# A change to a kernel

A Trainium2 kernel in raw Bass. Each change is traced through the code before it is run; then its result is given, and at the end why.

## The inputs

From the reference program:

~~~python
kernel_name = 'mk_gnn_resnorm_d4_gnn_r64_0a89d3'
~~~

The reference program's inputs, by name, type and shape:

~~~text
x: float32 [100000, 48]
src: int32 [25000]
dst: int32 [25000]
edge_attr_40: float32 [25000, 40]
edge_attr_48: float32 [25000, 48]
edge_weight: float32 [25000]
node_type_119: int32 [100000]
node_vec: float32 [100000]
L0_gnn_eps: float32 [1]
L1_gnn_W: float32 [48, 48]
L1_gnn_b: float32 [48]
L2_gnn_W: float32 [48, 48]
L2_gnn_b: float32 [48]
L3_gnn_W1: float32 [48, 40]
L3_gnn_b1: float32 [48]
L3_gnn_W2: float32 [48, 48]
L3_gnn_b2: float32 [48]
L3_gnn_emb: float32 [119, 32]
L3_gnn_adaptW: float32 [32, 32]
L3_gnn_gamma: float32 [48]
L3_gnn_beta: float32 [48]
~~~

## The kernel

This version passes the check below. Parts that the changes do not touch are left out, as marked.

~~~python
from contextlib import ExitStack, contextmanager
import concourse.bass as bass
from concourse import mybir
P = 128
D = 48
N = 100000
CN = 784
NP = P * CN
E = 25000
CE = 196
EP = P * CE
R = 28
H = 14
NBLK = CE // R
DBLK = CN // R
PER = DBLK // NBLK
XW = 52
RW = 98
A_DIM = 40
Z = 120
G = 32
EPS = 1e-5
SORT_C = 256
SORT_P = EP // SORT_C
SKIP = float(1 << 20)
HALF_NODES = NP // 2
F32 = mybir.dt.float32
I32 = mybir.dt.int32
# ... lines 29 to 31 left out
    def __init__(self, sem, step=1):
        self.sem, self.step, self.n, self.turn = sem, step, 0, 0
    def add(self):
        self.n += self.step
        return self.step
    def up(self, times=1):
        self.n += self.step * times
        return self.now()
    def now(self):
        return self.turn + self.n
def sort_turns():
    now, turns = 0, []
    for m in range(1, 16):
        if m > 8:
            turns.append(now)
            now = (now + 1 + m - 8) % 2
            turns.append(now)
            now = (now + 1) % 2
        now = (now + min(m, 8)) % 2
    return turns, now
@contextmanager
def loop(eng, times, per):
    with eng.Fori(0, times) as i:
        before = {c: c.n for c in per}
        for c, k in per.items():
            c.turn = i * (k * c.step)
        yield i
        for c, k in per.items():
            assert c.n - before[c] == k * c.step, (c.sem, c.n - before[c], k * c.step)
            c.turn = 0
    for c, k in per.items():
        c.n = before[c] + times * k * c.step
def bass_gnn(nc, A, OUT):
    ALU, ACT, X = mybir.AluOpType, mybir.ActivationFunctionType, mybir.AxisListType.X
    ctx = ExitStack()
    with ctx:
        def sb(name, shape, dt=F32):
            return ctx.enter_context(nc.sbuf_tensor(name, shape, dt))
# ... lines 70 to 82 left out
        SRT = dram("sorted_src", [P * SORT_C + 2], I32)
        def blk(table, k, w=D):
            return table.rearrange("(p c) d -> p c d", p=P)[:, bass.ds(k * R, R), 0:w]
        MG = sb("MG", [P, 1 + CE, D])
        M = MG[:, 1:1 + CE, :]
        XS = sb("XS", [P, CE, D])
        GX = sb("GX", [P, CE, D + 2])
        ring = sb("ring", [P, 2, H, RW])
        idx = sb("idx", [P, 2, H], I32)
        sumb = sb("sumb", [P, 2, D * (H + 1)])
        din = sb("din", [P, 2, R * XW])
        du = sb("du", [P, 2, R, D])
        sq = sb("sq", [P, 2, R, D])
# ... lines 96 to 102 left out
        c2s = sb("c2s", [P, 1])
        srs = sb("srs", [P, 2, R])
        deg = sb("deg", [P, CN])
        srcI = sb("srcI", [P, CE], I32)
        dstI = sb("dstI", [P, CE], I32)
        dstS = sb("dstS", [P, CE], I32)
        key = sb("key", [P, CE])
        keyn = sb("keyn", [P, CE])
        cont = sb("cont", [P, CE])
# ... lines 112 to 114 left out
        cnt = sb("cnt", [P, CE])
        put = sb("put", [P, CE], I32)
        zs = sb("zs", [P, CE])
        zd = sb("zd", [P, CE])
        nv = sb("nv", [P, CE])
        dg = sb("dg", [P, CE])
        t0 = sb("t0", [P, CE])
# ... lines 122 to 124 left out
        ident = sb("ident", [P, P])
        identb = sb("identb", [P, P], BF16)
# ... lines 127 to 130 left out
        w2b = sb("w2b", [97, 96])
# ... lines 132 to 139 stand in the diff
        psgn = sb("psgn", [P, 8])
        va = sb("va", [P, SORT_C])
        vb = sb("vb", [P, SORT_C])
        zero1 = sb("zero1", [P, 1])
# ... lines 144 to 147 left out
        gflat = GX[:, :, :].rearrange("p c w -> p (c w)")
# ... lines 149 to 154 left out
        embT = gflat[0:G, 6000:6000 + Z]
        adT = gflat[0:G, 6200:6200 + G]
        dy = gflat[:, 3000:3000 + 2 * R * D].rearrange("p (h c d) -> p h c d", h=2, d=D)
        ohs = du[:, :, :, :].rearrange("p h c d -> p (h c d)")[:, 0:R * Z // 2].bitcast(BF16).rearrange(
            "p (c z) -> p c z", z=Z)
        ohd = sq[:, :, :, :].rearrange("p h c d -> p (h c d)")[:, 0:R * Z // 2].bitcast(BF16).rearrange(
# ... lines 161 to 178 stand in the diff
        psA, psB, psC, psG = ps("psA"), ps("psB"), ps("psC"), ps("psG")
        psO = [ps("psO0"), ps("psO1"), psA, psB]
        S = {n: sem(n) for n in (
# ... lines 182 to 185 left out
            "centered", "squared", "var_ready", "std_ready",
# ... lines 187 to 196 stand in the diff
        @block.sync
        def _(sp):
            consts, edges, ea48 = views("consts", "edges", "ea48")
            for to, of in ((srcI[:, :], A["src"][1:EP + 1]), (dstI[:, :], A["dst"][1:EP + 1]),
                           (t0[:, :].bitcast(I32), A["dst"][2:EP + 2]), (cnt[:, :].bitcast(I32), A["dst"][0:EP]),
                           (ew, A["ew"])):
                sp.dma_start(to, of.rearrange("(p c) -> p c", p=P)).then_inc(edges.sem, edges.add())
# ... lines 204 to 210 stand in the diff
            sp.dma_start(c2e[:, :], A["eps"].broadcast_to([P, 1])).then_inc(consts.sem, consts.add())
            sp.dma_start(M, A["ea48"].rearrange("(p c) d -> p c d", p=P)).then_inc(ea48.sem, ea48.add())
            ld, st = views("ld0", "ld1"), views("st0", "st1")
            xld = views("xa_ld0", "xa_ld1")
            col_ready, = views("col_ready")
# ... lines 216 to 222 left out
            with loop(sp, DBLK // 2 - 1, {xld[0]: 1, xld[1]: 1, st[0]: 1, st[1]: 1, col_ready: 2}) as i:
                for h in range(2):
                    xa_store(h, 2 * i + h)
                for h in range(2):
                    sp.wait_ge(st[h].sem, st[h].now())
                    xa_load(h, 2 * i + 2 + h)
            for h in range(2):
                xa_store(h, DBLK - 2 + h)
# ... lines 231 to 236 stand in the diff
                sp.dma_start(din[:, h, 0:R * w], blk(table, k, w).rearrange("p c d -> p (c d)")).then_inc(ld[h].sem, ld[h].add())
            def store(h, k, tables):
                sp.wait_ge(out_ready.sem, out_ready.up())
                for buf, table in tables:
                    sp.dma_start(blk(table, k), buf[:, h, :, :]).then_inc(st[h].sem, st[h].add())
            def dense(table, w, tables, before=None):
# ... lines 243 to 254 left out
                for h in range(2):
                    sp.wait_ge(st[h].sem, st[h].now())
# ... lines 257 to 280 stand in the diff
            dense(X2, D, [(do, X3), (do, X3C)], scattered)
            dense(X3C, D, [(do, OUT)])
            sp.wait_ge(s_done.sem, s_done.up(2))
        @block.gpsimd
        def _(pool):
# ... lines 286 to 333 left out
            scatter(X2)
# ... lines 335 to 342 stand in the diff
            scatter(OUT)
        @block.scalar
        def _(act):
# ... lines 346 to 375 left out
            def take(h, uses):
                act.wait_ge(fill[h].sem, fill[h].up(H))
                for to, of in uses:
                    nc.scalar.activation(to, of, ACT.Copy).then_inc(own.sem, own.add())
                act.wait_ge(own.sem, own.now())
                act.sem_inc(S["ring_free"], 1)
                act.sem_inc(S["kept"], 1)
# ... lines 383 to 391 left out
            def norm(units, scale=1.0 / D):
                squares(units)
                roots(units, scale)
# ... lines 395 to 406 left out
            def function(of, what=ACT.Sqrt):
# ... lines 408 to 431 stand in the diff
                for q in range(PER // 2):
                    ahead = not (last and q == PER // 2 - 1)
# ... lines 434 to 441 left out
            with loop(act, NBLK - 1, {stage_free: 2, rows_new: 1, centered: PER, var_ready: PER, trans: 4 * PER}) as i:
# ... lines 443 to 466 stand in the diff
                give_back(2 * i + 1, 1)
# ... lines 468 to 505 left out
        def _(pe):
# ... lines 507 to 517 left out
            def product(blocks, weights):
# ... lines 519 to 529 left out
                for k in range(4 * len(blocks)):
# ... lines 531 to 533 left out
                    for j in range(2 if g == 3 else 4):
                        last = T.matmul(psO[g][:, j * 96:(j + 1) * 96], hT[0:97, g % 2, j * P:(j + 1) * P],
                                        weights[:, :], start=True, stop=True)
# ... lines 537 to 543 stand in the diff
            def count_edges(g, start, stop):
                pe.wait_ge(hot.sem, hot.up())
                for c in range(2):
                    last = T.matmul((psA, psB)[c][:, 0:CN // 2], ohp[:, g, :],
                                    ohc[:, g, c * (CN // 2):(c + 1) * (CN // 2)],
                                    start=start, stop=stop, skip_group_check=True)
                last.then_inc(S["counted"], 1)
            for g in range(4):
                count_edges(g, g == 0, False)
            with loop(pe, CE // 4 - 2, {hot: 4}) as i:
                for g in range(4):
# ... lines 555 to 560 stand in the diff
                ld[h].n = 16 * DBLK // 2
# ... lines 562 to 597 stand in the diff
                    last.then_inc(S["mlp_g"], 1)
# ... lines 599 to 604 left out
                    product([(su_rows, None)], weights)
# ... lines 606 to 616 stand in the diff
            products(w2b)
# ... lines 618 to 620 left out
        def _(dve):
            V = nc.vector
            own, = views("dve")
            def one(instruction):
                instruction.then_inc(own.sem, own.add())
                dve.wait_ge(own.sem, own.now())
            def along(t, w=D):
                return t.unsqueeze(2).broadcast_to([P, t.shape[1], w])
# ... lines 629 to 635 left out
            def ask_act():
                dve.sem_inc(S["ask_act"], 1)
                dve.wait_ge(act_done.sem, act_done.up())
            def ask_pe():
                dve.sem_inc(S["ask_pe"], 1)
                dve.wait_ge(pe_done.sem, pe_done.up())
# ... lines 642 to 646 left out
            dve.wait_ge(S["consts"], 16 * 17)
            one(V.tensor_scalar(c2e[:, :], c2e[:, :], 2.0, None, ALU.add))
            one(V.tensor_scalar(rows[:, 0, :], rows[:, 0, :], 0.0, None, ALU.max))
            dve.sem_inc(S["init"], 1)
# ... lines 651 to 657 stand in the diff
                one(V.tensor_copy(to[:, :], psG[0:D + 1, 0:P]))
            def order(key, after, before):
                V.tensor_tensor(end[:, :], key, after, ALU.not_equal).then_inc(own.sem, own.add())
                one(V.tensor_tensor(cont[:, :], key, before, ALU.is_equal))
                V.tensor_scalar(carry[:, 0:1], end[:, CE - 1:CE], -1.0, 1.0, ALU.mult, ALU.add).then_inc(own.sem, own.add())
                one(V.tensor_scalar(pre[:, :], key, key[:, 0:1], cont[:, 0:1], ALU.is_equal, ALU.mult))
                one(V.tensor_scalar(suf[:, :], key, key[:, CE - 1:CE], carry[:, 0:1], ALU.is_equal, ALU.mult))
                flipped(fullT, pre[:, CE - 1:CE])
# ... lines 666 to 669 left out
                dve.sem_inc(S["idx_ready"], 1)
# ... lines 671 to 694 left out
                                    ).then_inc(S["hot"], 1)
# ... lines 696 to 701 stand in the diff
            def scan(h):
                part = slice(h * D * (H + 1), (h + 1) * D * (H + 1))
                return V.tensor_tensor_scan(sums_row[:, part], mask_row, terms_row[:, part], 0.0, ALU.mult, ALU.add)
# ... lines 705 to 717 stand in the diff
                                ).then_inc(own.sem, own.add())
# ... lines 719 to 721 left out
                one(V.tensor_scalar(terms[:, 0, :, 1:H + 1], terms[:, 0, :, 1:H + 1], 0.0, None, ALU.max))
# ... lines 723 to 728 stand in the diff
            def counts(of):
                one(V.tensor_tensor_scan(cnt[:, :], cont[:, :], of, 0.0, ALU.mult, ALU.add))
            def carries(with_counts):
                V.memset(shT[:, 0:1], 0.0).then_inc(own.sem, own.add())
                V.tensor_copy(tail[:, 0:D], M[:, CE - 1, :]).then_inc(own.sem, own.add())
# ... lines 734 to 744 left out
            def norm(units, factor=None, free=False, stores=False, keep=None):
                for h, x, u, out in units:
                    V.tensor_reduce(mu[:, h, :], x, X, ALU.add).then_inc(own.sem, own.add())
                dve.wait_ge(own.sem, own.now())
                for h, x, u, out in units:
                    V.scalar_tensor_tensor(u, along(mu[:, h, :]), -1.0 / D, x, ALU.mult, ALU.add
                                           ).then_inc(S["centered"], 1)
                for h, x, u, out in units:
                    dve.wait_ge(squared.sem, squared.up())
                    if free:
                        dve.sem_inc(S["in_free"], 1)
                    V.tensor_reduce(var[:, h, :], sq[:, h, :, :], X, ALU.add).then_inc(S["var_ready"], 1)
                for h, x, u, out in units:
                    dve.wait_ge(std_ready.sem, std_ready.up())
                    V.reciprocal(srs[:, h, :], std[:, h, :]).then_inc(own.sem, own.add())
                    if keep:
                        V.tensor_copy(keep(h), var[:, h, :]).then_inc(own.sem, own.add())
                dve.wait_ge(own.sem, own.now())
                for h, x, u, out in units:
                    if stores:
                        dve.wait_ge(st[h].sem, st[h].now())
                    if factor is None:
                        V.tensor_tensor(out, u, along(srs[:, h, :]), ALU.mult).then_inc(own.sem, own.add())
                    else:
                        V.scalar_tensor_tensor(out, u, factor, along(srs[:, h, :]), ALU.mult, ALU.mult
                                               ).then_inc(own.sem, own.add())
                dve.wait_ge(own.sem, own.now())
            NORM1, NORM2 = 3, 6
            DU = [du[:, h, :, :] for h in range(2)]
            DO = [do[:, h, :, :] for h in range(2)]
            pair = [(h, DU[h], DU[h], DO[h]) for h in range(2)]
            def wide(h, w):
                return din[:, h, 0:R * w].rearrange("p (c w) -> p c w", w=w)[:, :, 0:D]
            one(V.memset(t0[:, :], 1.0))
# ... lines 779 to 787 stand in the diff
                    norm([(h, wide(h, XW), DU[h], DO[h]) for h in range(2)], factor=c2e[:, 0:1], free=True, stores=True)
                    for h in range(2):
# ... lines 790 to 804 stand in the diff
                    n = 4 if g == 3 else 8
# ... lines 806 to 824 left out
            V.tensor_copy(zbd, zd[:, :]).then_inc(own.sem, own.add())
# ... lines 826 to 829 left out
# ... lines 830 to 839 stand in the diff
                dve.sem_inc(S["hots"], 1)
                for g in range(R // 4):
# ... lines 842 to 864 stand in the diff
            ask_act()
# ... lines 866 to 868 left out
            def update_by_product():
                with loop(dve, NBLK, {own: 2 + 1 + NORM1, mm: 4, mm_used: 4, squared: 1, std_ready: 1}) as i:
# ... lines 871 to 876 left out
# ... lines 877 to 882 stand in the diff
                V.tensor_tensor_scan(M[:, ::-1, f], t0[:, ::-1], M[:, ::-1, f], 0.0, ALU.mult, ALU.add).then_inc(own.sem, own.add())
# ... lines 884 to 891 left out
            with loop(dve, NBLK, {own: 3}) as i:
                cols = bass.ds(i * R, R)
# ... lines 894 to 956 stand in the diff
            with loop(dve, NBLK, {own: 2 * (4 + NORM2), ld[0]: 2, ld[1]: 2, st[0]: 4, st[1]: 4,
                                  squared: PER, std_ready: PER}) as i:
                for q in range(PER // 2):
                    for h in range(2):
                        dve.wait_ge(ld[h].sem, ld[h].up())
# ... lines 962 to 1032 left out
def kernel(**inputs):
# ... lines 1034 to 1039 left out
    def padded(a, rows, width):
        out = np.zeros((rows, width), a.dtype)
        out[:a.shape[0], :a.shape[1]] = a
        return out
# ... lines 1044 to 1057 left out
    psgn = np.ones((P, 8), f32)
    psgn[:, 0] = 1 - 2 * (place & 1)
    for m in range(9, 16):
        now = (place >> (m - 8)) & 1 if m < 15 else 0
        psgn[:, m - 8] = (1 - 2 * now) * (1 - 2 * ((place >> (m - 9)) & 1))
# ... lines 1063 to 1069 stand in the diff
        "ident": np.eye(P, dtype=f32), "identb": np.eye(P).astype(ml_dtypes.bfloat16),
# ... lines 1071 to 1077 stand in the diff
        "eps": f["L0_gnn_eps"][None],
# ... lines 1079 to 1086 left out
~~~

## The check

Each version is built for the chip and then run in the instruction-level simulator with its race detector on. The run must end, and the outputs must be finite and agree with the reference within bounds. A version can fail by a data race, a semaphore race, a deadlock, NaN or inf, wrong values, a read of memory that it has not written, or a refusal by the build. The simulator fills memory that was never written with NaN and refuses most reads of bytes that still belong to an earlier tile.

## Change 1, to the kernel above

~~~diff
--- before.py
+++ after.py
@@ -132,8 +132,7 @@
         wm1 = sb("wm1", [A_DIM, D])
         bm1 = sb("bm1", [D, 1])
         wm2 = sb("wm2", [D + 1, D])
-        embw = sb("embw", [Z, G])
-        eaw = sb("eaw", [Z, G])
+        logit = sb("logit", [Z, 3, Z], BF16)
         rows = sb("rows", [P, 3, D])
         c2e = sb("c2e", [P, 1])
         lneps = sb("lneps", [P, 1])
@@ -161,18 +160,19 @@
             "p (c z) -> p c z", z=Z)
         zbs = du[:, :, :, :].rearrange("p h c d -> p (h c d)")[:, 1700:1700 + CE // 2].bitcast(BF16)
         zbd = du[:, :, :, :].rearrange("p h c d -> p (h c d)")[:, 1800:1800 + CE // 2].bitcast(BF16)
-        pos = din[:, 1, 0:SORT_C].bitcast(I32)
-        ea = din[:, 0, 0:R * A_DIM].rearrange("p (c a) -> p c a", a=A_DIM)
+        pos = gflat[:, 7000:7000 + SORT_C].bitcast(I32)
+        aez = gflat[0:G, 6800:6800 + Z]
+        pair_f = gflat[0:Z, 6400:6400 + Z]
+        part_f = gflat[0:Z, 6600:6600 + Z]
+        dflat = din[:, :, :].rearrange("p h w -> p (h w)")
+        eaT = [dflat[0:A_DIM, k * 512:(k + 1) * 512] for k in (0, 1, 2, 3, 0, 1, 2)]
         doflat = do[:, :, :, :].rearrange("p h c d -> p (h c d)")
-        eaT = doflat[0:A_DIM, 0:512]
         h1T = doflat[0:D + 1, 512:1024]
-        zT = doflat[0:Z, 1024:2048]
-        ejs = [doflat[:, 2048 + 128 * k:2048 + 128 * k + 4 * G].rearrange("p (c g) -> p c g", g=G) for k in range(2)]
-        prod = sq[:, 1, R - 4:R, 0:G]
+        zT = doflat[0:Z, 0:256].bitcast(BF16)
+        prod = sq[:, :, :, :].rearrange("p h c d -> p (h c d)")[:, 1700:1700 + 4 * Z].rearrange("p (c z) -> p c z", z=Z)
         gsum = doflat[:, 2400:2400 + 4 * D].rearrange("p (c d) -> p c d", d=D)
         lg = sb("lg", [P, 4])
         iotaz = sb("iotaz", [P, Z], BF16)
-        cib = sb("cib", [P, R])
         restT = sb("restT", [D + 1, P])
         ew = t1[:, :]
         psT = [ps("psT0"), ps("psT1")]
@@ -187,10 +187,10 @@
             "fill0", "fill1", "ring_free", "kept", "scanned", "xs_free", "sc0", "sc1", "stage_free",
             "rows_ready", "rows_new", "idx_ready", "s_done",
             "h_ready", "trans", "hT_ready", "mm", "mm_used", "ask_act", "act_done", "ask_pe", "pe_done",
-            "mlp_ld", "mlp_free", "hots", "mlp_t", "mlp_a", "mlp_o", "mlp_g", "mlp_used",
+            "mlp_ld0", "mlp_ld1", "mlp_ld2", "mlp_ld3", "mlp_free", "hots", "mlp_t", "mlp_a", "mlp_o", "mlp_g", "mlp_used",
             "rec_ready", "rec_st", "srt_ready", "srt_st", "srt_ld")}
         FROM_DMA = ("consts", "edges", "ea48", "xa_ld0", "xa_ld1", "ld0", "ld1", "st0", "st1",
-                    "fill0", "fill1", "sc0", "sc1", "mlp_ld", "rec_st", "srt_st", "srt_ld")
+                    "fill0", "fill1", "sc0", "sc1", "mlp_ld0", "mlp_ld1", "mlp_ld2", "mlp_ld3", "rec_st", "srt_st", "srt_ld")
         def views(*names):
             return [Count(S[n], 16 if n in FROM_DMA else 1) for n in names]
         block = ctx.enter_context(nc.Block())
@@ -204,7 +204,7 @@
             sp.dma_start(vb[0:SORT_P, :].bitcast(I32), A["src"][1:EP + 1].rearrange("(p c) -> p c", p=SORT_P)).then_inc(edges.sem, edges.add())
             for to, name in ((iota, "iota"), (iotaz[:], "iotaz"), (ident[:], "ident"), (identb[:], "identb"),
                              (w1b[:], "w1b"), (w2b[:], "w2b"), (wm1[:], "wm1"), (bm1[:], "bm1"), (wm2[:], "wm2"),
-                             (embw[:], "emb"), (embT, "embT"), (adT, "adT"), (psgn[:], "psgn")):
+                             (embT, "embT"), (adT, "adT"), (psgn[:], "psgn"), (pos, "pos")):
                 sp.dma_start(to, A[name]).then_inc(consts.sem, consts.add())
             for j, name in enumerate(("b2", "gamma", "beta")):
                 sp.dma_start(rows[:, j, :], A[name].broadcast_to([P, D])).then_inc(consts.sem, consts.add())
@@ -231,6 +231,11 @@
             for h in range(2):
                 sp.wait_ge(st[h].sem, st[h].now())
             sp.sem_inc(S["xa_done"], 1)
+            srt_ready, srt_st, srt_ld = views("srt_ready", "srt_st", "srt_ld")
+            sp.wait_ge(srt_ready.sem, srt_ready.up())
+            sp.dma_start(SRT[1:P * SORT_C + 1].rearrange("(p c) -> p c", p=P), vb[:, :].bitcast(I32)).then_inc(srt_st.sem, srt_st.add())
+            sp.dma_start(SRT[0:1].rearrange("(p c) -> p c", p=1), zero1[0:1, 0:1].bitcast(I32)).then_inc(srt_st.sem, srt_st.add())
+            sp.wait_ge(srt_st.sem, srt_st.now())
             in_free, out_ready = views("in_free", "out_ready")
             def load(h, k, table, w):
                 sp.wait_ge(in_free.sem, in_free.up())
@@ -257,24 +262,21 @@
                 sp.sem_inc(S["short_done"], 1)
             dense(A["xaux"], XW, [(do, X1), (dy, Y1)])
             dense(X1, D, [(do, X2)])
-            mld, mfree = views("mlp_ld", "mlp_free")
-            with loop(sp, NBLK, {mld: 1, mfree: 1}) as i:
-                sp.wait_ge(mfree.sem, mfree.up())
-                sp.dma_start(ea, A["ea40"].rearrange("(p c) a -> p c a", p=P)[:, bass.ds(i * R, R), :]).then_inc(mld.sem, mld.add())
-            sp.dma_start(pos, A["pos"]).then_inc(consts.sem, consts.add())
+            mld, (mfree,) = views("mlp_ld0", "mlp_ld1", "mlp_ld2", "mlp_ld3"), views("mlp_free")
+            with loop(sp, NBLK, {mld[0]: 2, mld[1]: 2, mld[2]: 2, mld[3]: 1, mfree: R // 4}) as i:
+                for g in range(R // 4):
+                    sp.wait_ge(mfree.sem, mfree.up())
+                    sp.dma_start(eaT[g], A["ea40T"][:, bass.ds(i * (R // 4) + g, 1), :].rearrange("a g w -> a (g w)")
+                                 ).then_inc(mld[g % 4].sem, mld[g % 4].add())
             rec_ready, rec_st = views("rec_ready", "rec_st")
             recv = REC.rearrange("(p c) w -> p c w", p=P)
             sp.wait_ge(rec_ready.sem, rec_ready.up())
             sp.dma_start(recv[:, :, D:RW], GX[:, :, :]).then_inc(rec_st.sem, rec_st.add())
+            sp.wait_ge(srt_ready.sem, srt_ready.up())
+            for at, to in ((1, zs), (2, zd), (0, cnt)):
+                sp.dma_start(to[:, :].bitcast(I32), SRT[at:at + EP].rearrange("(p c) -> p c", p=P)).then_inc(srt_ld.sem, srt_ld.add())
             sp.wait_ge(rec_ready.sem, rec_ready.up())
             sp.dma_start(recv[:, :, 0:D], M).then_inc(rec_st.sem, rec_st.add())
-            srt_ready, srt_st, srt_ld = views("srt_ready", "srt_st", "srt_ld")
-            sp.wait_ge(srt_ready.sem, srt_ready.up())
-            sp.dma_start(SRT[1:P * SORT_C + 1].rearrange("(p c) -> p c", p=P), vb[:, :].bitcast(I32)).then_inc(srt_st.sem, srt_st.add())
-            sp.dma_start(SRT[0:1].rearrange("(p c) -> p c", p=1), zero1[0:1, 0:1].bitcast(I32)).then_inc(srt_st.sem, srt_st.add())
-            sp.wait_ge(srt_st.sem, srt_st.now())
-            for at, to in ((1, t0), (2, keyn), (0, cont)):
-                sp.dma_start(to[:, :].bitcast(I32), SRT[at:at + EP].rearrange("(p c) -> p c", p=P)).then_inc(srt_ld.sem, srt_ld.add())
             s_done, = views("s_done")
             def scattered():
                 sp.wait_ge(s_done.sem, s_done.up(2))
@@ -335,8 +337,10 @@
             pool.wait_ge(idx_ready.sem, idx_ready.up())
             gather(X2, D, srcI)
             pool.wait_ge(rec_st.sem, rec_st.up(2))
+            pool.wait_ge(idx_ready.sem, idx_ready.up())
             gather(REC, RW, dstI)
             pool.wait_ge(short_done.sem, short_done.up())
+            pool.wait_ge(idx_ready.sem, idx_ready.up())
             scatter(X3)
             gather(X3, D, dstS)
             pool.wait_ge(short_done.sem, short_done.up())
@@ -408,24 +412,40 @@
                 act.wait_ge(ask.sem, ask.up())
                 nc.scalar.activation(of, of, what).then_inc(S["act_done"], 1)
             pair = [(0, du[:, 0, :, :]), (1, du[:, 1, :, :])]
-            with loop(act, NBLK, {own: 4, fill[0]: H, fill[1]: H}) as i:
-                for h in range(2):
-                    cols = bass.ds((2 * i + h) * H, H)
-                    take(h, [(XS[:, cols, :], ring[:, h, :, 0:D]),
-                             (zs[:, cols], ring[:, h, :, D + 1].bitcast(I32))])
+            xld = views("xa_ld0", "xa_ld1")
+            def source_rows(c, h):
+                cols = bass.ds(c * H, H)
+                take(h, [(XS[:, cols, :], ring[:, h, :, 0:D]),
+                         (zs[:, cols], ring[:, h, :, D + 1].bitcast(I32))])
+            def degrees(k):
+                for h in range(2):
+                    act.wait_ge(xld[h].sem, xld[h].up())
+                    nc.scalar.activation(din[:, h, :].rearrange("p (c w) -> p c w", w=XW)[:, :, D + 3],
+                                         deg[:, bass.ds((k + h) * R, R)], ACT.Copy).then_inc(S["col_ready"], 1)
+            with loop(act, 3, {own: 4, fill[0]: H, fill[1]: H}) as i:
+                for h in range(2):
+                    source_rows(2 * i + h, h)
+            act.wait_ge(S["deg_done"], 1)
+            with loop(act, 3, {own: 4, fill[0]: H, fill[1]: H, xld[0]: 4, xld[1]: 4}) as i:
+                for h in range(2):
+                    degrees(8 * i + 4 * h)
+                    degrees(8 * i + 4 * h + 2)
+                    source_rows(2 * i + 6 + h, h)
+            for h in range(2):
+                degrees(24 + 2 * h)
+                source_rows(12 + h, h)
             function(deg[:, :])
-            with loop(act, NBLK, {own: 8, fill[0]: H, fill[1]: H, xs_free: 2, centered: PER + 1,
-                                  var_ready: PER + 1, ask: 1}) as i:
-                act.wait_ge(xs_free.sem, xs_free.up(2))
-                for h in range(2):
+            with loop(act, NBLK, {own: 8, fill[0]: H, fill[1]: H, xs_free: 2, centered: PER, var_ready: PER}) as i:
+                for h in range(2):
+                    norm(pair, c2s[:, 0:1])
+                    act.wait_ge(xs_free.sem, xs_free.up())
                     cols = bass.ds((2 * i + h) * H, H)
                     take(h, [(XS[:, cols, :], ring[:, h, :, 0:D]),
                              (nv[:, cols], ring[:, h, :, D]),
                              (zd[:, cols], ring[:, h, :, D + 1].bitcast(I32)),
                              (dg[:, cols], ring[:, h, :, D + 3])])
-                for _ in range(PER // 2):
-                    norm(pair, c2s[:, 0:1])
-                function(cib[:, :])
+            function(t0[:, :])
+            with loop(act, NBLK, {centered: 1, var_ready: 1}) as i:
                 norm([(0, su[:, :, :])])
             def short1(i, last=False):
                 to_stage(M, i)
@@ -443,24 +463,20 @@
                 short1(i)
             short1(NBLK - 1, True)
             function(t1[:, :], ACT.Sin)
-            mt, mo = views("mlp_t", "mlp_o")
-            with loop(act, NBLK, {mt: 3 * R // 4, mo: R // 4, fill[0]: H, fill[1]: H, spread: 6, scanned: 2,
-                                  returned: 2}) as i:
+            mt, = views("mlp_t")
+            mfree = S["mlp_free"]
+            with loop(act, NBLK, {mt: 2 * R // 4, fill[0]: H, fill[1]: H, spread: 6, scanned: 2, returned: 2}) as i:
+                def one_hots():
+                    act.wait_ge(mt.sem, mt.up())
+                    nc.scalar.activation(zT, psO[0][0:Z, 0:256].bitcast(BF16), ACT.Copy).then_inc(S["mlp_a"], 1)
                 take_terms(2 * i, 0)
-                def operands():
+                one_hots()
+                for g in range(R // 4):
                     act.wait_ge(mt.sem, mt.up())
-                    nc.scalar.activation(zT, psO[0][0:Z, :].bitcast(BF16), ACT.Copy).then_inc(S["mlp_a"], 1)
-                    act.wait_ge(mt.sem, mt.up())
-                    nc.scalar.activation(eaT, psT[0][0:A_DIM, :], ACT.Copy).then_inc(S["mlp_a"], 1)
-                operands()
-                for g in range(R // 4):
-                    act.wait_ge(mo.sem, mo.up())
-                    nc.scalar.activation(ejs[g % 2], (psB, psC)[g % 2][:, 4 * G:8 * G].rearrange("p (c g) -> p c g", g=G),
-                                         ACT.Copy).then_inc(S["mlp_a"], 1)
-                    act.wait_ge(mt.sem, mt.up())
+                    act.sem_inc(mfree, 1)
                     nc.scalar.activation(h1T[0:D, :], psA[0:D, :], ACT.Silu, bias=bm1[:, 0:1]).then_inc(S["mlp_a"], 1)
                     if g + 1 < R // 4:
-                        operands()
+                        one_hots()
                     if g == 2:
                         give_back(2 * i, 0)
                         take_terms(2 * i + 1, 1)
@@ -537,7 +553,9 @@
                     last.then_inc(S["mm"], 1)
                     if k + 2 < 4 * len(blocks):
                         turn(k + 2)
-            T.matmul(psG[0:Z, 0:G], embT[:, :], adT[:, :], start=True, stop=True).then_inc(S["pe_done"], 1)
+            T.matmul(psG[0:G, 0:Z], adT, embT, start=True, stop=True).then_inc(S["pe_done"], 1)
+            pe.wait_ge(ask.sem, ask.up())
+            T.matmul(psG[0:Z, 0:Z], embT, aez, start=True, stop=True).then_inc(S["pe_done"], 1)
             flip()
             flip()
             pe.sem_inc(S["counted"], 4)
@@ -555,6 +573,11 @@
                     count_edges(g, False, False)
             for g in range(4):
                 count_edges(g, False, g == 3)
+            for n in sort_turns()[0]:
+                pe.wait_ge(ask.sem, ask.up())
+                for h in range(2):
+                    last = T.transpose(psT[0][:, h * P:(h + 1) * P], (vb, va)[n][:, h * P:(h + 1) * P], ident[:, :])
+                last.then_inc(S["pe_done"], 1)
             flip()
             flip_back(0)
             for h in range(2):
@@ -562,36 +585,33 @@
             with loop(pe, NBLK, {ld[0]: PER // 2, ld[1]: PER // 2, hT_ready: 4 * PER, mm_used: 4 * PER}) as i:
                 for _ in range(PER // 2):
                     product([(din[:, h, :], h) for h in range(2)], w1b)
-            hots, mld, ma, mused = views("hots", "mlp_ld", "mlp_a", "mlp_used")
-            with loop(pe, NBLK, {hots: 1, mld: 1, ma: 4 * R // 4, mused: R // 4}) as i:
-                def operands(g):
-                    for k, oh in enumerate((ohs, ohd)):
-                        for j in range(4):
-                            last = T.transpose(psO[0][0:Z, :].bitcast(BF16)[:, (4 * k + j) * P:(4 * k + j + 1) * P],
-                                               oh[:, 4 * g + j, :], identb[:, :])
-                    last.then_inc(S["mlp_t"], 1)
+            hots, ma, mused = views("hots", "mlp_a", "mlp_used")
+            mld = views("mlp_ld0", "mlp_ld1", "mlp_ld2", "mlp_ld3")
+            with loop(pe, NBLK, {hots: 1, mld[0]: 2, mld[1]: 2, mld[2]: 2, mld[3]: 1, ma: 2 * R // 4, mused: R // 4}) as i:
+                def one_hots(g):
                     for j in range(4):
-                        last = T.transpose(psT[0][0:A_DIM, j * P:(j + 1) * P], ea[:, 4 * g + j, :], ident[:, :])
+                        last = T.transpose(psO[0][0:Z, 0:256].bitcast(BF16)[:, j * P:(j + 1) * P],
+                                           ohs[:, 4 * g + j, :], identb[:, :])
                     last.then_inc(S["mlp_t"], 1)
                 pe.wait_ge(hots.sem, hots.up())
-                pe.wait_ge(mld.sem, mld.up())
                 pe.sem_inc(S["pe_turns"], 1)
-                operands(0)
+                one_hots(0)
                 for g in range(R // 4):
                     bank = (psB, psC)[g % 2]
                     pe.wait_ge(ma.sem, ma.up())
                     pe.wait_ge(mused.sem, mused.up())
+                    pe.sem_inc(S["pe_turns"], 1)
                     for j in range(4):
-                        T.matmul(bank[:, j * G:(j + 1) * G], zT[:, j * P:(j + 1) * P], embw[:, :], start=True, stop=True)
-                        last = T.matmul(bank[:, (4 + j) * G:(5 + j) * G], zT[:, (4 + j) * P:(5 + j) * P], eaw[:, :],
-                                        start=True, stop=True)
+                        for part in range(3):
+                            last = T.matmul(bank[:, j * Z:(j + 1) * Z], zT[:, j * P:(j + 1) * P], logit[:, part, :],
+                                            start=part == 0, stop=part == 2)
                     last.then_inc(S["mlp_o"], 1)
+                    pe.wait_ge(mld[g % 4].sem, mld[g % 4].up())
+                    pe.sem_inc(S["pe_turns"], 1)
+                    T.matmul(psA[0:D, :], wm1[:, :], eaT[g], start=True, stop=True).then_inc(S["mlp_t"], 1)
+                    if g + 1 < R // 4:
+                        one_hots(g + 1)
                     pe.wait_ge(ma.sem, ma.up())
-                    pe.sem_inc(S["pe_turns"], 1)
-                    T.matmul(psA[0:D, :], wm1[:, :], eaT, start=True, stop=True).then_inc(S["mlp_t"], 1)
-                    if g + 1 < R // 4:
-                        operands(g + 1)
-                    pe.wait_ge(ma.sem, ma.up(2))
                     for j in range(4):
                         last = T.matmul((psG, psT[1])[g % 2][:, j * D:(j + 1) * D],
                                         h1T[:, j * P:(j + 1) * P], wm2[:, :], start=True, stop=True)
@@ -606,11 +626,6 @@
             products(w1b)
             flip()
             flip_back(1)
-            for n in sort_turns()[0]:
-                pe.wait_ge(ask.sem, ask.up())
-                for h in range(2):
-                    last = T.transpose(psT[0][:, h * P:(h + 1) * P], (vb, va)[n][:, h * P:(h + 1) * P], ident[:, :])
-                last.then_inc(S["pe_done"], 1)
             flip()
             flip()
             flip_back(0)
@@ -651,7 +666,14 @@
             dve.sem_inc(mm_used.sem, mm_used.up(4))
             dve.sem_inc(S["in_free"], 2)
             dve.wait_ge(pe_done.sem, pe_done.up())
-            one(V.tensor_copy(eaw[:, :], psG[0:Z, 0:G]))
+            one(V.tensor_copy(aez, psG[0:G, 0:Z]))
+            ask_pe()
+            one(V.tensor_copy(pair_f, psG[0:Z, 0:Z]))
+            for part in range(3):
+                one(V.tensor_copy(logit[:, part, :], pair_f))
+                if part < 2:
+                    one(V.tensor_copy(part_f, logit[:, part, :]))
+                    one(V.tensor_tensor(pair_f, pair_f, part_f, ALU.subtract))
             def flipped(to, column):
                 one(V.tensor_copy(tail[:, :], column.broadcast_to([P, D + 1])))
                 ask_pe()
@@ -696,6 +718,7 @@
             dve.wait_ge(counted.sem, counted.up(4))
             V.tensor_copy(deg[:, 0:CN // 2], psA[:, 0:CN // 2]).then_inc(own.sem, own.add())
             one(V.tensor_copy(deg[:, CN // 2:CN], psB[:, 0:CN // 2]))
+            dve.sem_inc(S["deg_done"], 1)
             mask_row, terms_row, sums_row = (t.rearrange("p d c -> p (d c)") for t in (
                 mask[:, :, :], terms[:, :, :, :].rearrange("p h d c -> p (h d) c"),
                 sums[:, :, :, :].rearrange("p h d c -> p (h d) c")))
@@ -705,13 +728,51 @@
             def summed(h, parts=3):
                 dve.wait_ge(spread.sem, spread.up(parts))
                 scan(h).then_inc(S["scanned"], 1)
+            one(V.tensor_copy(va[0:SORT_P, :], vb[0:SORT_P, :].bitcast(I32)))
+            one(V.memset(vb[96:P, :], 3.4028234e38))
+            one(V.tensor_scalar(vb[0:SORT_P, :], va[0:SORT_P, :], float(HALF_NODES), float(65536 - HALF_NODES),
+                                ALU.is_ge, ALU.mult))
+            one(V.scalar_tensor_tensor(va[0:SORT_P, :], va[0:SORT_P, :], 256.0, vb[0:SORT_P, :], ALU.add, ALU.add))
+            vi = vb[0:SORT_P, :].bitcast(I32)
+            one(V.tensor_copy(vi, va[0:SORT_P, :]))
+            one(V.tensor_scalar(vi, vi, 15, None, ALU.logical_shift_left))
+            one(V.tensor_tensor(vi, vi, pos[0:SORT_P, :], ALU.bitwise_or))
+            now = [vb, va]
+            def compare(d):
+                lo, hi = (now[0][:, :].rearrange("p (b two d) -> p b two d", two=2, d=d)[:, :, j, :] for j in range(2))
+                a, b = (now[1][:, :].rearrange("p (b two d) -> p b two d", two=2, d=d)[:, :, j, :] for j in range(2))
+                V.tensor_tensor(a, lo, hi, ALU.min).then_inc(own.sem, own.add())
+                one(V.tensor_tensor(b, lo, hi, ALU.max))
+                now.reverse()
+            def turned():
+                dve.sem_inc(S["ask_pe"], 1)
+                dve.wait_ge(pe_done.sem, pe_done.up())
+                one(V.tensor_copy(now[1][:, :], psT[0][:, 0:SORT_C]))
+                now.reverse()
+            def negate(m):
+                v = now[0][:, :].rearrange("p (b two d) -> p b two d", two=2, d=1 << m)[:, :, 1, :]
+                one(V.tensor_scalar(v, v, -1.0, None, ALU.mult))
+            for m in range(1, 16):
+                if m >= 9:
+                    one(V.tensor_scalar(now[0][:, :], now[0][:, :], psgn[:, m - 8:m - 7], None, ALU.mult))
+                elif m == 8:
+                    negate(7)
+                    one(V.tensor_scalar(now[0][:, :], now[0][:, :], psgn[:, 0:1], None, ALU.mult))
+                else:
+                    if m > 1:
+                        negate(m - 1)
+                    negate(m)
+                if m > 8:
+                    turned()
+                    for b in range(m - 9, -1, -1):
+                        compare(1 << b)
+                    turned()
+                for b in range(min(m, 8) - 1, -1, -1):
+                    compare(1 << b)
+            assert now[0] is vb
+            dve.sem_inc(S["srt_ready"], 1)
             dve.wait_ge(S["ea48"], 16)
-            with loop(dve, DBLK // 2, {own: 6, xld[0]: 1, xld[1]: 1, kept: 1, st[0]: 1, st[1]: 1}) as i:
-                for h in range(2):
-                    dve.wait_ge(xld[h].sem, xld[h].up())
-                    V.tensor_copy(din[:, h, :].rearrange("p (c w) -> p c w", w=XW)[:, :, D + 3],
-                                  deg[:, bass.ds((2 * i + h) * R, R)]).then_inc(S["col_ready"], 1)
-                    st[h].n += 16
+            with loop(dve, 2 * NBLK, {own: 6, kept: 1}) as i:
                 dve.wait_ge(kept.sem, kept.up())
                 cols = bass.ds(i * H, H)
                 V.tensor_tensor(terms[:, 0, :, 1:H + 1].rearrange("p d c -> p c d"), M[:, cols, :], XS[:, cols, :], ALU.add
@@ -723,6 +784,9 @@
                 one(scan(0))
                 dve.sem_inc(S["xs_free"], 1)
                 one(V.tensor_copy(M[:, cols, :], sums[:, 0, :, 1:H + 1].rearrange("p d c -> p c d")))
+            for h in range(2):
+                st[h].n = 16 * DBLK // 2
+                dve.wait_ge(st[h].sem, st[h].now())
             one(V.tensor_scalar(deg[:, :], deg[:, :], 1.0, None, ALU.max))
             ask_act()
             one(V.reciprocal(deg[:, :], deg[:, :]))
@@ -779,9 +843,8 @@
             counts(t0[:, :])
             carries(True)
             one(V.scalar_tensor_tensor(c2s[:, :], c2e[:, :], 1.0 / D, c2e[:, :], ALU.mult, ALU.mult))
-            per = {own: 2 * NORM2 + 6 + NORM1, ld[0]: 2, ld[1]: 2, st[0]: 4, st[1]: 4, kept: 2,
-                   squared: PER + 1, std_ready: PER + 1, act_done: 1}
-            with loop(dve, NBLK, per) as i:
+            with loop(dve, NBLK, {own: 2 * NORM2, ld[0]: 2, ld[1]: 2, st[0]: 4, st[1]: 4,
+                                  squared: PER, std_ready: PER}) as i:
                 for q in range(PER // 2):
                     for h in range(2):
                         dve.wait_ge(ld[h].sem, ld[h].up())
@@ -790,15 +853,16 @@
                         V.tensor_tensor(dy[:, h, :, :], DO[h], along(deg[:, bass.ds((PER * i + 2 * q + h) * R, R)]), ALU.mult
                                         ).then_inc(S["out_ready"], 1)
                         st[h].n += 32
-                dve.wait_ge(kept.sem, kept.up(2))
+            dve.wait_ge(kept.sem, kept.up(2 * NBLK))
+            one(V.tensor_scalar(t0[:, :], dg[:, :], 1.0, None, ALU.max))
+            ask_act()
+            one(V.reciprocal(t0[:, :], t0[:, :]))
+            with loop(dve, NBLK, {own: 4 + NORM1, squared: 1, std_ready: 1}) as i:
                 cols = bass.ds(i * R, R)
-                V.tensor_scalar(cib[:, :], dg[:, cols], 1.0, None, ALU.max).then_inc(own.sem, own.add())
                 carried(cols)
-                ask_act()
-                V.reciprocal(cib[:, :], cib[:, :]).then_inc(own.sem, own.add())
                 one(V.scalar_tensor_tensor(su[:, :, :], XS[:, cols, :], c2e[:, 0:1], M[:, cols, :], ALU.mult, ALU.add))
                 norm([(0, su[:, :, :], su[:, :, :], XS[:, cols, :])])
-                one(V.tensor_tensor(M[:, cols, :], XS[:, cols, :], along(cib[:, :]), ALU.mult))
+                one(V.tensor_tensor(M[:, cols, :], XS[:, cols, :], along(t0[:, cols]), ALU.mult))
                 dve.sem_inc(S["rows_new"], 1)
             def taken(h, x):
                 for g in range(4):
@@ -830,10 +894,10 @@
             ask_act()
             one(V.scalar_tensor_tensor(t1[:, :], t1[:, :], 1.0, t0[:, :], ALU.add, ALU.mult))
             one(V.tensor_tensor(t1[:, :], t1[:, :], nv[:, :], ALU.mult))
-            dve.sem_inc(S["mlp_free"], 1)
+            dve.sem_inc(S["mlp_free"], 3)
             dve.sem_inc(S["mlp_used"], 2)
-            ma, mg = views("mlp_a", "mlp_g")
-            with loop(dve, NBLK, {own: 2 + 4 * R // 4, ma: 4 * R // 4, mg: R // 4, spread: 6}) as i:
+            mo, mg = views("mlp_o", "mlp_g")
+            with loop(dve, NBLK, {own: 2 + 4 * R // 4, mo: R // 4, mg: R // 4, spread: 6}) as i:
                 cols = bass.ds(i * R, R)
                 V.tensor_tensor(ohs, down(iotaz[:, :]), along(zbs[:, cols], Z), ALU.is_equal).then_inc(own.sem, own.add())
                 one(V.tensor_tensor(ohd, down(iotaz[:, :]), along(zbd[:, cols], Z), ALU.is_equal))
@@ -842,23 +906,22 @@
                     if g in (0, 4):
                         summed(g // 4)
                     c4 = bass.ds(i * R + 4 * g, 4)
-                    dve.wait_ge(ma.sem, ma.up(3 if g == 0 else 4))
-                    one(V.tensor_tensor(prod, (psB, psC)[g % 2][:, 0:4 * G].rearrange("p (c g) -> p c g", g=G),
-                                        ejs[g % 2], ALU.mult))
+                    dve.wait_ge(mo.sem, mo.up())
+                    one(V.tensor_tensor(prod, (psB, psC)[g % 2][:, 0:4 * Z].rearrange("p (c z) -> p c z", z=Z),
+                                        ohd[:, 4 * g:4 * g + 4, :], ALU.mult))
                     one(V.tensor_reduce(lg[:, :], prod, X, ALU.add))
                     dve.wait_ge(mg.sem, mg.up())
                     one(V.tensor_tensor(gsum, (psG, psT[1])[g % 2][:, 0:4 * D].rearrange(
                         "p (c d) -> p c d", d=D), along(lg[:, :]), ALU.add))
                     dve.sem_inc(S["mlp_used"], 1)
                     one(V.tensor_tensor(GX[:, c4, 0:D], gsum, along(t1[:, c4]), ALU.mult))
-                ma.n += 1
-                dve.sem_inc(S["mlp_free"], 1)
             dve.wait_ge(returned.sem, returned.up(2 * NBLK))
             V.tensor_copy(GX[:, :, D], nv[:, :]).then_inc(own.sem, own.add())
             one(V.tensor_copy(GX[:, :, D + 1].bitcast(I32), dstI[:, :]))
             dve.sem_inc(S["rec_ready"], 1)
             carries(False)
             one(V.tensor_scalar(t0[:, :], cnt[:, :], 1.0, None, ALU.max))
+            dve.sem_inc(S["srt_ready"], 1)
             ask_act()
             one(V.reciprocal(t0[:, :], t0[:, :]))
             one(V.tensor_scalar(t1[:, :], dg[:, :], 1.0, None, ALU.max))
@@ -877,6 +940,14 @@
                     norm([(0, DU[0], DU[0], XS[:, cols, :])])
                     dve.sem_inc(S["rows_new"], 1)
             update_by_product()
+            dve.wait_ge(S["srt_ld"], 16 * 3)
+            V.tensor_copy(dstS[:, :], zs[:, :].bitcast(I32)).then_inc(own.sem, own.add())
+            one(V.tensor_scalar(zs[:, :].bitcast(I32), zs[:, :].bitcast(I32), 15, None, ALU.logical_shift_right))
+            one(V.tensor_copy(zs[:, :], zs[:, :].bitcast(I32)))
+            one(V.tensor_scalar(keyn[:, :], zs[:, :], 65536.0, -float(65536 - HALF_NODES), ALU.is_ge, ALU.mult))
+            one(V.scalar_tensor_tensor(key[:, :], zs[:, :], -256.0, keyn[:, :], ALU.add, ALU.add))
+            one(V.tensor_copy(srcI[:, :], key[:, :]))
+            dve.sem_inc(S["idx_ready"], 1)
             one(V.tensor_tensor(M, XS[:, :, :], along(end[:, :]), ALU.mult))
             one(V.tensor_scalar(t0[:, :], end[:, :], -1.0, 1.0, ALU.mult, ALU.add))
             for f in range(D):
@@ -894,63 +965,16 @@
                 carried(cols, suf)
                 one(V.tensor_tensor(M[:, cols, :], M[:, cols, :], along(t1[:, cols]), ALU.mult))
             dve.sem_inc(S["rec_ready"], 1)
-            one(V.tensor_copy(va[0:SORT_P, :], vb[0:SORT_P, :].bitcast(I32)))
-            one(V.memset(vb[96:P, :], 3.4028234e38))
-            one(V.tensor_scalar(vb[0:SORT_P, :], va[0:SORT_P, :], float(HALF_NODES), float(65536 - HALF_NODES),
-                                ALU.is_ge, ALU.mult))
-            one(V.scalar_tensor_tensor(va[0:SORT_P, :], va[0:SORT_P, :], 256.0, vb[0:SORT_P, :], ALU.add, ALU.add))
-            vi = vb[0:SORT_P, :].bitcast(I32)
-            one(V.tensor_copy(vi, va[0:SORT_P, :]))
-            one(V.tensor_scalar(vi, vi, 15, None, ALU.logical_shift_left))
-            dve.wait_ge(S["consts"], 16 * 18)
-            one(V.tensor_tensor(vi, vi, pos[0:SORT_P, :], ALU.bitwise_or))
-            now = [vb, va]
-            def compare(d):
-                lo, hi = (now[0][:, :].rearrange("p (b two d) -> p b two d", two=2, d=d)[:, :, j, :] for j in range(2))
-                a, b = (now[1][:, :].rearrange("p (b two d) -> p b two d", two=2, d=d)[:, :, j, :] for j in range(2))
-                V.tensor_tensor(a, lo, hi, ALU.min).then_inc(own.sem, own.add())
-                one(V.tensor_tensor(b, lo, hi, ALU.max))
-                now.reverse()
-            def turned():
-                dve.sem_inc(S["ask_pe"], 1)
-                dve.wait_ge(pe_done.sem, pe_done.up())
-                one(V.tensor_copy(now[1][:, :], psT[0][:, 0:SORT_C]))
-                now.reverse()
-            def negate(m):
-                v = now[0][:, :].rearrange("p (b two d) -> p b two d", two=2, d=1 << m)[:, :, 1, :]
-                one(V.tensor_scalar(v, v, -1.0, None, ALU.mult))
-            for m in range(1, 16):
-                if m >= 9:
-                    one(V.tensor_scalar(now[0][:, :], now[0][:, :], psgn[:, m - 8:m - 7], None, ALU.mult))
-                elif m == 8:
-                    negate(7)
-                    one(V.tensor_scalar(now[0][:, :], now[0][:, :], psgn[:, 0:1], None, ALU.mult))
-                else:
-                    if m > 1:
-                        negate(m - 1)
-                    negate(m)
-                if m > 8:
-                    turned()
-                    for b in range(m - 9, -1, -1):
-                        compare(1 << b)
-                    turned()
-                for b in range(min(m, 8) - 1, -1, -1):
-                    compare(1 << b)
-            assert now[0] is vb
-            dve.sem_inc(S["srt_ready"], 1)
             dve.wait_ge(S["srt_ld"], 16 * 3)
             dve.wait_ge(S["s_done"], 2)
-            one(V.tensor_scalar(dstI[:, :], t0[:, :].bitcast(I32), 0x7FFF, None, ALU.bitwise_and))
-            for t in (t0, keyn, cont):
+            one(V.tensor_scalar(dstI[:, :], dstS[:, :], 0x7FFF, None, ALU.bitwise_and))
+            dve.sem_inc(S["idx_ready"], 1)
+            for t in (zd, cnt):
                 V.tensor_scalar(t[:, :].bitcast(I32), t[:, :].bitcast(I32), 15, None, ALU.logical_shift_right).then_inc(own.sem, own.add())
             dve.wait_ge(own.sem, own.now())
-            V.tensor_copy(key[:, :], t0[:, :].bitcast(I32)).then_inc(own.sem, own.add())
-            V.tensor_copy(dg[:, :], keyn[:, :].bitcast(I32)).then_inc(own.sem, own.add())
-            one(V.tensor_copy(cnt[:, :], cont[:, :].bitcast(I32)))
-            order(key[:, :], dg[:, :], cnt[:, :])
-            one(V.tensor_scalar(t0[:, :], key[:, :], 65536.0, -float(65536 - HALF_NODES), ALU.is_ge, ALU.mult))
-            one(V.scalar_tensor_tensor(key[:, :], key[:, :], -256.0, t0[:, :], ALU.add, ALU.add))
-            one(V.tensor_copy(srcI[:, :], key[:, :]))
+            V.tensor_copy(keyn[:, :], zd[:, :].bitcast(I32)).then_inc(own.sem, own.add())
+            one(V.tensor_copy(dg[:, :], cnt[:, :].bitcast(I32)))
+            order(zs[:, :], keyn[:, :], dg[:, :])
             writers(key[:, :])
             one(V.memset(t0[:, :], 1.0))
             counts(t0[:, :])
@@ -1063,7 +1087,9 @@
     arrays = {
         "xaux": xaux,
         "src": edges(f["src"]), "dst": edges(f["dst"]),
-        "ea48": padded(f["edge_attr_48"], EP, D), "ea40": padded(f["edge_attr_40"], EP, A_DIM),
+        "ea48": padded(f["edge_attr_48"], EP, D), "ea40T": np.ascontiguousarray(
+            padded(f["edge_attr_40"], EP, A_DIM).reshape(P, CE // 4, 4, A_DIM).transpose(3, 1, 2, 0)
+        ).reshape(A_DIM, CE // 4, 4 * P),
         "ew": padded(f["edge_weight"][:, None], EP, 1)[:, 0],
         "iota": np.tile(np.arange(CN, dtype=np.int16), (P, 1)),
         "iotaz": np.tile(np.arange(Z), (P, 1)).astype(ml_dtypes.bfloat16),
@@ -1071,7 +1097,7 @@
         "w1b": twice(f["L1_gnn_W"], f["L1_gnn_b"]), "w2b": twice(f["L2_gnn_W"], f["L2_gnn_b"]),
         "wm1": np.ascontiguousarray(f["L3_gnn_W1"].T), "bm1": f["L3_gnn_b1"][:, None],
         "wm2": np.concatenate([f["L3_gnn_W2"].T, f["L3_gnn_b2"][None]]),
-        "emb": padded(f["L3_gnn_emb"], Z, G), "embT": np.ascontiguousarray(padded(f["L3_gnn_emb"], Z, G).T),
+        "embT": np.ascontiguousarray(padded(f["L3_gnn_emb"], Z, G).T),
         "adT": np.ascontiguousarray(f["L3_gnn_adaptW"].T),
         "psgn": psgn, "pos": np.arange(P * SORT_C, dtype=np.int32).reshape(P, SORT_C),
         "b2": f["L2_gnn_b"][None], "gamma": f["L3_gnn_gamma"][None], "beta": f["L3_gnn_beta"][None],
~~~

### Trace

**1. The diff in order.**
- Tiles: `embw`, `eaw`, `cib` go; `logit` [120,3,120] bf16 comes (720 B/partition against 368 B removed).
- Views: `pos`, `aez`, `pair_f`, `part_f` in `gflat`; `eaT` becomes four slots in `din`; `zT` and `prod` move.
- Semaphores: `mlp_ld` becomes four.
- SP: `pos` loads with the constants; the SRT store moves before the dense passes; MLP loads come per group; SRT reloads go to `zs`, `zd`, `cnt`.
- Pool: two more `idx_ready` waits.
- ACT: writes the degree column and drops two MLP evacuations.
- PE: second start-up matmul, sort transposes moved up, three-part logit matmul.
- DVE: logit split, early sort, early `srcI` decode.
- Host: `ea40T`, `embT`, no `emb`.

**2. Constants.** The name list has 9 + `embT`, `adT`, `psgn`, `pos` = 13, plus 3 rows and `eps` = 17. `dve.wait_ge(S["consts"], 16 * 17)` therefore covers `pos`, and the removed wait for 18 is not needed. In `gflat` (9800 words): `dy` 3000..5688, `embT` 6000..6120, `adT` 6200..6232, `pair_f` 6400..6520, `part_f` 6600..6720, `aez` 6800..6920, `pos` 7000..7256. These are disjoint. Views on lines 149 to 154 are left out. `pos` is read in the sort, before the `GX` writes of the MLP on the same engine.

**3. Start-up PE handshake.** The first matmul gives adaptW·embᵀ, [32,120]. DVE waits `pe_done`, copies to `aez`, and calls `ask_pe`. PE waits `ask` and writes [120,120] into `psG`; DVE copies it before the next ask from `flipped`. K = 32 for both operands, all fp32. The residual loop writes `logit`, reads it back after `one`, and subtracts, giving three bf16 parts. The sequence is ordered.

**4. Do the PE and DVE ask orders still match?** DVE: aez, two flips, counts, 14 `turned` calls, then the carries. PE: second product, `flip`, `flip`, counts, `sort_turns()[0]` (14 entries), then `flip`, `flip_back(0)`. They match. Each `turned` copies `psT[0]` before the next ask.

**5. Degree column on ACT.** `degrees` covers k = 0..23 in three trips (8 each), then 24..27: 28 `col_ready` increments, 14 per `xld`. `xld` per trip is 4 for each half, as declared. `fill` is H per half per trip. ACT reads `deg` after `deg_done`, which DVE raises after both copies. Could DVE's `max` on `deg` overtake ACT's reads? DVE first waits `st[h]` at 16·14 = 224; those stores follow `col_ready`, which follows the reads. Closed. The part of the `S` list that would hold `deg_done` (with `col_ready` and `pe_turns`) is left out.

**6. Early sort store.** SP finishes the xa stores, which need ACT and `deg_done`, then waits `srt_ready` 1. DVE reaches it without any SP event beyond constants and edges, so there is no cycle. `vb` is not rewritten afterwards. The write of `zero1` is in left-out lines.

**7. First sum loop and destination pass.** DVE raises `xs_free` 14 times; ACT takes one before each of 14 chunks. `kept` goes to 14, then `kept.up(2 * NBLK)` asks for 28. Only then is `dg` read and ACT asked; `function(t0[:, :])` stands at the matching place. Own counts: the old 6 held `cib`, reciprocal, `su`, `M` and two from `carried`; the new 4 is `carried` 2 + `su` + `M`. Correct.

**8. MLP input ring.** Slots are g % 4. DVE gives 3 credits; ACT gives one after each first-layer matmul. Load n needs matmuls up to n−3. Within a trip slot reuse is at distance 4. At the boundary load 7 reuses slot 0 of load 4, distance 3, and loads 8 and 9 reuse those of 5 and 6: covered exactly. Load 10 takes slot 3, last used by load 3. Each slot's semaphore has at most one DMA in flight, as the DMA rules of the Trainium skill want. Counts 2, 2, 2, 1 match. The last slot ends at word 2048 of 2912.

**9. Host layout.** `reshape(P,49,4,40).transpose(3,1,2,0)` puts edge column 4(7i+g)+j, partition p, at word j·128+p, as the slices of `h1T` expect.

**10. MLP handshakes.** `mlp_t` per trip: 7 one-hot transposes + 7 matmuls = 14. `mlp_a`: 7 `zT` + 7 Silu = 14. PE order T0, M0, T1, M1... meets ACT order zT0, Silu0, zT1. `psO[0]` is rewritten only after `ma` for the previous `zT`. `zT` is rewritten after `mt` of a transpose issued behind the matmuls that read it; the skill's tensor page says matmuls complete in program order. `h1T` is protected the same way by the next first-layer matmul. `psA` is rewritten after the Silu wait.

**11. Logit product.** Four slices of 120 fp32 = 1920 B, inside one 2 KiB bank. Each slice's three parts finish before the next start; the skill's PSUM page says a start clears bits and not data, so finished slices stay. DVE waits `mo` and `mg`; `mused` starts at 2 for two banks. `prod` at 1700..2180 clears `ohd` (1680 words). One PSUM input only. `ohs` is rewritten after `mg` of g = 6, behind all transposes. DVE own is 2 + 28.

**12. SRT reload.** `srt_ready` 2 follows the last printed read of `cnt`; `zs` and `zd` were used for `zbs` and `zbd` before. SP order rec, srt, rec matches DVE. `at` 1, 2, 0 feed `zs`, `zd`→`keyn`, `cnt`→`dg`, matching `order(zs, keyn, dg)`.

**13. Is `dstS` safe?** It holds raw keys until DVE masks it into `dstI`, then `idx_ready`. Pool waits for that before `gather(REC, RW, dstI)`, so a later refill of `dstS` from records is behind it. The copy is int32 to int32 of keys above 2^24. The skill says VectorE computes in fp32 with integers exact below 2^24, yet also describes copying bf16 data as int32 with the bytes kept. A lossy copy would spoil the low 15 bits, so this remains a risk; the same-dtype byte copy is the likelier reading.

**14. Early `idx_ready`.** `gather(X2, D, srcI)` can now start before DVE's `s_done` wait. Does X2's scatter still precede it? `scatter(X2)` is ahead on Pool, and `s_done` is not in `FROM_DMA`, so an engine raises it; its body is left out. A second question: DVE still reads `XS` in `V.tensor_tensor(M, XS...)` after that increment. If ACT's later take writes `XS` on `fill` alone, nothing printed orders the two. The take and its destination (lines 468 to 505) are left out, so no race is established.

**15. Weighing.** Every printed count balances, and the three-credit ring, `deg` reuse and the logit group are closed by named lines. The riskiest new access is the early gather of X2 rows behind `idx_ready`, whose ACT-side destination is not printed; after it comes the large-integer copy into `dstS`. For `dstI`, the closing line is the added `pool.wait_ge(idx_ready.sem, idx_ready.up())` before `gather(REC, RW, dstI)`. The forecast is a pass, with a data race on `XS` as the main alternative.

Verdict before the run: it passes the check (chance of passing: 62 in 100).

### Result

The version failed with a data race.

~~~text
RaceCondition: Single-core race (core 0)
WRITE(XS) without proper synchronization with prior op READ(XS) which is DVE instruction #1637, but this WRITE is only synchronized with DVE instructions through #1636.
Prior Instruction I-5455 : DVE TensorTensor out=[dt.float32@MG_set+48:[[9456, 128], [1, 9408]]] in=[dt.float32@XS_set:[[9408, 128], [1, 9408]], dt.float32@end_set:[[196, 128], [1, 196], [0, 48]]] op=AluOpType.mult  update:S[dve]++1
Current Instruction I-2480 : ACT Activation out=[dt.float32@XS_set:R[Activation_tmp_2478][[9408, 128], [1, 672]]] in=[dt.float32@ring_set:[[2744, 128], [98, 14], [1, 48]], 0, 1, 0] func=ActivationFunctionType.Copy  update:S[act]++1
~~~

## Trying a fix

Step 14 found this fault as its second question: DVE #1637, the whole-tile product from `XS` into `M`, follows `idx_ready`, so the ACT Copy I-2480 is ordered only through #1636. The increment must follow the product's completion; every gathered write then inherits that order.

~~~diff
--- before.py
+++ after.py
@@ -948,6 +948,6 @@
             one(V.scalar_tensor_tensor(key[:, :], zs[:, :], -256.0, keyn[:, :], ALU.add, ALU.add))
             one(V.tensor_copy(srcI[:, :], key[:, :]))
+            one(V.tensor_tensor(M, XS[:, :, :], along(end[:, :]), ALU.mult))
             dve.sem_inc(S["idx_ready"], 1)
-            one(V.tensor_tensor(M, XS[:, :, :], along(end[:, :]), ALU.mult))
             one(V.tensor_scalar(t0[:, :], end[:, :], -1.0, 1.0, ALU.mult, ALU.add))
             for f in range(D):
~~~

`one` waits for the product before `idx_ready` rises, so Pool's gather, its fill and the ACT write all follow the last printed read of `XS` there. Counts and waits are unchanged and no cycle appears, since the product needs nothing from that gather. Left-out bodies of `carries` and `carried`, the ACT targets of the record gather behind the second increment, and the large-integer copy into `dstS` could still hide a fault. Chance of passing: 77 in 100.

The patched version passed the check.

The run confirms that the order closes the race and that no second fault shows in the simulator; the patched version was not run on a chip. The patch cures the fault. It gives up only the overlap of the X2 gather with the multiply; the early `srcI` decode stays. "The increment must follow" is too strong: only the write of `XS` must. ACT could instead wait, before its first copy of those rows into `XS`, on a further semaphore raised after the multiply (not run).

## Why change 1 failed

Before the change, the `srcI` that `gather(X2, D, srcI)` uses was decoded only after the multiply and the whole sort, so this read of `XS` was already complete.

The rule, an overwrite by another engine needs proper synchronization with the last read, is the message's; the Trainium skill's architecture page calls unsynchronised access on independent engines a real hazard. A chip could be harmed, since nothing makes the multiply's read finish before the ACT write (not run).

The trace in hindsight. Step 14 found the pair, then left it open because the take's destination was not printed, and step 15 kept it only as the main alternative to a pass. Not seeing that call is no fault; forecasting a pass over it was. The printed `take` holds only `act.wait_ge(fill[h].sem, fill[h].up(H))` ahead of its copies, the printed takes of gathered source rows write `XS`, and the diff places a new release of `gather(X2, D, srcI)` directly above a full read of `XS`. That made a race the likelier forecast.

Step 15 named this gather as the riskiest access but offered a closing line for another one: the wait before `gather(REC, RW, dstI)` protects `dstI`, not `XS`.

Step 13 left the int32 copy into `dstS` as a risk. The patched version keeps that copy and passes, so it did not fail in the simulator; the chip is not settled by that. The counts in steps 5, 7, 8 and 10 hold on recount.

To carry over. When a change raises a gather's index semaphore earlier, list every read of the buffer where the gathered rows finally land, including through a copy on another engine, and require each such read to be complete before those rows can be written there.
